# A change to a kernel

A Trainium2 kernel in raw Bass. Each change is traced through the code before it is run; then its result is given, and at the end why.

## The inputs

From the reference program:

~~~python
kernel_name = 'mk_xattn_seq_d4_seqx_r8_687a22'
~~~

The reference program's inputs, by name, type and shape:

~~~text
x: float32 [4, 256, 256]
ctx_2048: float32 [4, 64, 256]
mask_BxS2_ik0: int32 [4, 64]
mask_BxS2_bf1: bool [4, 64]
L0_xattn_q_w: float32 [256, 256]
L0_xattn_q_b: float32 [256]
L0_xattn_kv_w: float32 [256, 512]
L0_xattn_kv_b: float32 [512]
L0_xattn_out_w: float32 [256, 256]
L0_xattn_out_b: float32 [256]
L0_xattn_postnorm_w: float32 [256]
L0_xattn_mlp_w1: float32 [256, 1024]
L0_xattn_mlp_b1: float32 [1024]
L0_xattn_mlp_w2: float32 [1024, 256]
L0_xattn_mlp_b2: float32 [256]
L1_xattn_ln1_scale: float32 [256]
L1_xattn_ln1_offset: float32 [256]
L1_xattn_wq1: float32 [256, 2048]
L1_xattn_bq1: float32 [2048]
L1_xattn_wk1: float32 [256, 2048]
L1_xattn_bk1: float32 [2048]
L1_xattn_wv1: float32 [256, 2048]
L1_xattn_bv1: float32 [2048]
L1_xattn_wo1: float32 [2048, 256]
L1_xattn_bo1: float32 [256]
L1_xattn_bias_k1: float32 [1, 1, 16, 128]
L1_xattn_bias_v1: float32 [1, 1, 16, 128]
L1_xattn_ln2_scale: float32 [256]
L1_xattn_ln2_offset: float32 [256]
L1_xattn_wq2: float32 [256, 2048]
L1_xattn_bq2: float32 [2048]
L1_xattn_wk2: float32 [256, 2048]
L1_xattn_bk2: float32 [2048]
L1_xattn_wv2: float32 [256, 2048]
L1_xattn_bv2: float32 [2048]
L1_xattn_wo2: float32 [2048, 256]
L1_xattn_bo2: float32 [256]
L1_xattn_bias_k2: float32 [1, 1, 16, 128]
L1_xattn_bias_v2: float32 [1, 1, 16, 128]
L1_xattn_ln_mlp_scale: float32 [256]
L1_xattn_ln_mlp_offset: float32 [256]
L1_xattn_w_fc1: float32 [256, 1024]
L1_xattn_b_fc1: float32 [1024]
L1_xattn_w_fc2: float32 [1024, 256]
L1_xattn_b_fc2: float32 [256]
L2_xattn_ln1_w: float32 [256]
L2_xattn_ln1_b: float32 [256]
L2_xattn_q_w: float32 [256, 256]
L2_xattn_q_b: float32 [256]
L2_xattn_k_w: float32 [256, 256]
L2_xattn_k_b: float32 [256]
L2_xattn_v_w: float32 [256, 256]
L2_xattn_v_b: float32 [256]
L2_xattn_cproj_w: float32 [256, 256]
L2_xattn_cproj_b: float32 [256]
L2_xattn_ln2_w: float32 [256]
L2_xattn_ln2_b: float32 [256]
L2_xattn_fc_w: float32 [256, 1024]
L2_xattn_fc_b: float32 [1024]
L2_xattn_proj_w: float32 [1024, 256]
L2_xattn_proj_b: float32 [256]
L3_xattn_ln1_scale: float32 [256]
L3_xattn_ln1_offset: float32 [256]
L3_xattn_wq1: float32 [256, 2048]
L3_xattn_bq1: float32 [2048]
L3_xattn_wk1: float32 [256, 2048]
L3_xattn_bk1: float32 [2048]
L3_xattn_wv1: float32 [256, 2048]
L3_xattn_bv1: float32 [2048]
L3_xattn_wo1: float32 [2048, 256]
L3_xattn_bo1: float32 [256]
L3_xattn_bias_k1: float32 [1, 1, 16, 128]
L3_xattn_bias_v1: float32 [1, 1, 16, 128]
L3_xattn_ln2_scale: float32 [256]
L3_xattn_ln2_offset: float32 [256]
L3_xattn_wq2: float32 [256, 2048]
L3_xattn_bq2: float32 [2048]
L3_xattn_wk2: float32 [256, 2048]
L3_xattn_bk2: float32 [2048]
L3_xattn_wv2: float32 [256, 2048]
L3_xattn_bv2: float32 [2048]
L3_xattn_wo2: float32 [2048, 256]
L3_xattn_bo2: float32 [256]
L3_xattn_bias_k2: float32 [1, 1, 16, 128]
L3_xattn_bias_v2: float32 [1, 1, 16, 128]
L3_xattn_ln_mlp_scale: float32 [256]
L3_xattn_ln_mlp_offset: float32 [256]
L3_xattn_w_fc1: float32 [256, 1024]
L3_xattn_b_fc1: float32 [1024]
L3_xattn_w_fc2: float32 [1024, 256]
L3_xattn_b_fc2: float32 [256]
~~~

## The kernel

This version passes the check below. Parts that the changes do not touch are left out, as marked.

~~~python
import numpy as np
from contextlib import ExitStack
import concourse.bass as bass
from concourse import mybir
F32 = mybir.dt.float32
F32R = mybir.dt.float32r
I32 = mybir.dt.int32
U8 = mybir.dt.uint8
ACT = mybir.ActivationFunctionType
ALU = mybir.AluOpType
AX = mybir.AxisListType
P = 128
D = 256
DH = D // P
B = 4
S = 256
C = 64
TOK = B * S
TILES = TOK // P
H = 16
PAIRS = H // 2
HD = 16
# ... lines 23 to 25 left out
KEYS0 = S + C
VO = HD + 1
MASKED = -1.0e30
# ... lines 29 to 31 left out
COLS = {}
def _col(name, n):
    COLS[name] = (sum(w for _, w in COLS.values()), n)
for _l, _i in ATTN:
    _col(f"{_l}_bq{_i}", 2 * H)
    for _v in ("bk", "bv", "bias_k"):
        _col(f"{_l}_{_v}{_i}", H)
    _col(f"{_l}_ln{_i}_scale", DH)
    _col(f"{_l}_ln{_i}_offset", DH)
for _l in ("L1", "L3"):
# ... lines 42 to 52 stand in the diff
_col("L2_ln1_w", DH)
_col("L2_ln1_b", DH)
_col("L2_q_b", 4)
_col("L2_k_b", 4)
_col("L2_v_b", DH)
_col("L2_ln2_w", DH)
_col("L2_ln2_b", DH)
_col("L2_fc_b", FT)
_col("zero", DH)
# ... lines 62 to 79 left out
def build(nc, t):
    ctx = ExitStack()
    with ctx:
        def sb(name, shape, dt=F32):
            return ctx.enter_context(nc.sbuf_tensor(name, shape, dt))
# ... lines 85 to 91 stand in the diff
        ident = sb("ident", [P, P])
        perm = sb("perm", [VO, VO])
        ones = sb("ones", [2, P])
# ... lines 95 to 117 stand in the diff
        Ab = sb("Ab", [P, DH, 2, H])
        cb = sb("cb", [2, 2, PAIRS, 4, C], F32R)
        cbb = sb("cbb", [2, 2, H], F32R)
        cb_round = sb("cb_round", [2, B * C + 1], F32R)
# ... lines 122 to 147 left out
        qT2 = arena[:, 4096:5120].rearrange("p (k m n) -> p k m n", k=2, m=4)
        on = arena[:, 5120:5632].rearrange("p (k n) -> p k n", k=2)
        oT = sb("oT", [P, 2, DH, P])
        hid = arena[:, 0:4096].rearrange("p (k f n) -> p k f n", k=2, f=FT)
        ps = ctx.enter_context(nc.psum_tensor("ps", [P, 8, 512], F32))
# ... lines 153 to 159 stand in the diff
        in_ring = [sem(f"in_ring{i}") for i in range(RING)]
        stored = sem("stored")
        pool_set = sem("pool_set")
        consts_ready = sem("consts_ready")
        mask_ready = sem("mask_ready")
        ones_ready = sem("ones_ready")
        xb_ready = sem("xb_ready")
        proj_ps = sem("proj_ps")
        proj_act = sem("proj_act")
        proj_dve = sem("proj_dve")
        s0_ps = sem("s0_ps")
# ... lines 171 to 178 stand in the diff
        t0_ps = sem("t0_ps")
        pt0_act = sem("pt0_act")
        pt0_dve = sem("pt0_dve")
        kv_ps = sem("kv_ps")
# ... lines 183 to 209 left out
        rows_done = sem("rows_done")
# ... lines 211 to 215 left out
        oT_ready = sem("oT_ready")
# ... lines 217 to 225 left out
        def col(name, i=0, n=1):
            at = COLS[name][0] + i
            return cols[:, at:at + n]
# ... lines 229 to 241 left out
        NJ = len(JOBS)
        NJ0 = NJ - 8
        def act_jobs(n):
            return (n + 1) // 2
        OUT0 = 2 * PAIRS + 4
        block = ctx.enter_context(nc.Block())
# ... lines 248 to 261 stand in the diff
            sp.dma_start(brow[:, :, :], t["brow"]).then_inc(in_w0, 16)
            def load_mlp(l):
                if l > 0:
                    sp.wait_ge(rows_done, rows_before(f"M{l - 1}") + B)
                sp.dma_start(w1[:, :, :], t["w1"][l]).then_inc(in_mlp, 16)
                sp.dma_start(w2[:, :, :], t["w2"][l]).then_inc(in_mlp, 16)
            def load_keys(a):
                if a > 0:
                    sp.wait_ge(vwb_ps, 2 * a - 1)
                sp.dma_start(bvz[:, :, :], t["bvz"][a]).then_inc(in_bv, 16)
                for h in range(H):
                    n = a * H + h
                    if n >= RING:
                        sp.wait_ge(head_used, n - RING + 1)
                    sp.dma_start(ring[:, n % RING, :], t["heads"][a, h]).then_inc(in_ring[n % RING], 16)
# ... lines 277 to 280 left out
            sp.wait_ge(head_used, 2 * H)
            sp.dma_start(wp2, t["wp2"]).then_inc(in_l2, 16)
            sp.dma_start(vw2, t["vw2"]).then_inc(in_l2, 16)
            load_mlp(2)
            sp.wait_ge(rows_done, rows_before("M2"))
# ... lines 286 to 288 left out
            for b in range(B):
                sp.wait_ge(rows_done, rows_before("M3") + b + 1)
                sp.dma_start(t["out"][b], x[:, 2 * b:2 * b + 2, :]).then_inc(stored, 16)
            sp.wait_ge(stored, 16 * B)
        @block.gpsimd
        def _(pool):
# ... lines 295 to 297 left out
            g.memset(ones[:, :], 1.0).then_inc(pool_set, 1)
            g.memset(e16[:, :], 0.0).then_inc(pool_set, 1)
            g.memset(e16q[:, :], 0.0).then_inc(pool_set, 1)
            g.memset(e48[:, :], 0.0).then_inc(pool_set, 1)
# ... lines 302 to 314 left out
            g.memset(e16[:, HD:VO], 1.0).then_inc(pool_set, 1)
            g.memset(e16q[:, :].rearrange("p (q r) -> p q r", q=4)[:, :, HD:HD + 1], 1.0).then_inc(pool_set, 1)
            g.memset(e48[:, :].rearrange("p (q r) -> p q r", q=2)[:, :, 48:49], 1.0).then_inc(pool_set, 1)
            pool.wait_ge(pool_set, 16)
            g.memset(VC[0:C, :, :, 0, HD:VO], 1.0).then_inc(pool_set, 1)
            pool.wait_ge(pool_set, 17)
            g.memset(VC[C:P, :, :, 1, HD:VO], 1.0).then_inc(pool_set, 1)
            pool.wait_ge(pool_set, 18)
            g.memset(neg_half[:, :], -0.5).then_inc(consts_ready, 1)
# ... lines 324 to 359 stand in the diff
                g.tensor_tensor(rstd[:, k, 0:width], var[:, k, 0:width], neg_half[:, 0:width], ALU.pow)\
                    .then_inc(rstd_ready, 1)
            def first_norms(a):
                power(f"T{a}", 0, 1)
                power(f"T{a}", 1, 1)
            def tokens(a):
                for n in range(TILES):
                    k = n % 2
                    if n + 2 < TILES:
                        power(f"T{a}", n + 2, 1)
                    pool.wait_ge(rinv_ready, 8 * a + n + 1)
                    pm = prob[:, k, 0:H // 2 * C].rearrange("p (h c) -> p h c", c=C)
                    g.tensor_tensor(pm, pm, rinv[:, k, 0:H // 2].unsqueeze(2).broadcast_to([P, H // 2, C]), ALU.mult)
                    pb = prob[:, k, H * C:H * C + H]
                    g.tensor_tensor(pb, pb, rinv[:, k, :], ALU.mult).then_inc(p_ready, 1)
# ... lines 375 to 413 left out
        def _(pe):
            mm = nc.tensor.matmul
            def project(lo, hi):
                for n in range(lo, hi):
                    kind, l, i, j = JOBS[n]
                    if n >= 7:
                        pe.wait_ge(proj_act if (n - 7) % 2 == 0 else proj_dve, (n - 7) // 2 + 1)
                    o = ps[:, n % 7, :]
                    if kind == "kc":
# ... lines 423 to 429 stand in the diff
                            m = mm(o[:, 0:D], ctxD[:, d, i, :], w[:, d, :], start=(d == 0), stop=(d == 1))
                        m.then_inc(proj_ps, 1)
                    else:
                        rows = kinT[:, :, i // 2, C + (i % 2) * P:C + (i % 2 + 1) * P]
                        for d in range(DH):
# ... lines 435 to 457 stand in the diff
                    pe.wait_ge(kq_ready, 2 * pair + 2)
                    if n >= 2:
                        pe.wait_ge(p0_ready, n - 1)
                    for e in range(2):
                        j = 2 * u + e
                        q = KQ[C * e:C * e + C, pair % 3, 1, u * P:(u + 1) * P]
                        kc = KQ[C * e:C * e + C, pair % 3, 0, 0:C]
                        lat = KQ[C * e:C * e + C, pair % 3, 0, C:KEYS0]
                        if e == 0:
                            mm(ps[:, j, 0:S], q, lat, start=True, stop=True)
                            mm(ps[:, j, S:KEYS0], q, kc, start=True, stop=True)
                        else:
                            last = mm(ps[:, j, 0:KEYS0], q, KQ[C * e:C * e + C, pair % 3, 0, :], start=True, stop=True)
                    last.then_inc(s0_ps, 1)
# ... lines 472 to 480 left out
                def values(n):
                    pair, b, r, u = pair_of(n)
# ... lines 483 to 488 left out
                    mm(o, pT[:, k, 2, :], VC[:, b, r, :, :].rearrange("p e c -> p (e c)"), start=True, stop=False)
                    for e in range(2):
                        for v in range(2):
                            last = mm(o[:, e * VO:(e + 1) * VO], pT[:, k, 3 * e + v, :], V0[:, 2 * b + v, 2 * r + e, :],
                                      start=False, stop=(e == 1 and v == 1))
                    last.then_inc(pv0_ps, 1)
                def output_turn(g):
                    pe.wait_ge(pv0_used, 2 * PAIRS * (g // 2 + 1))
                    for d in range(DH):
                        last = nc.tensor.transpose(ps[:, 7, d * P:(d + 1) * P], on0[:, g, d * P:(d + 1) * P], ident[:, :])
                    last.then_inc(oT_ps, 1)
                def output(g):
                    k = g % 2
                    pe.wait_ge(oT_ready, g + 1)
# ... lines 503 to 536 stand in the diff
                    output(g)
            def heads_kv(a, h):
                n = a * H + h
# ... lines 540 to 544 left out
                for d in range(DH):
                    mm(ps[:, k, 0:B * C], w[:, d * P:(d + 1) * P], ctxT[:, 0, d, :], start=(d == 0), stop=(d == 1))
                for d in range(DH):
                    last = mm(ps[:, k, 256:512], w[:, 256 + d * P:256 + (d + 1) * P], ctxT[:, h % 2, d, :],
# ... lines 549 to 558 left out
            def keys(a, seq):
                l, i = ATTN[a]
                def products(h):
# ... lines 562 to 569 left out
                    mm(ps[0:2, 4, 0:B * C + 1], col(f"{l}_bq{i}", 2 * h, 2), KT[:, k, :], start=True, stop=True).then_inc(a_ps, 1)
                    pe.wait_ge(v_ready, n + 1)
                    if h == 0:
                        pe.wait_ge(rows_done, rows_before(f"T{a}"))
# ... lines 574 to 582 left out
                    mm(ps[0:VO, 7, 0:D], bvz[:, h, :], w[:, 768:1024], start=(h == 0), stop=False).then_inc(head_used, 1)
# ... lines 584 to 591 left out
                mm(ps[0:VO, 7, 0:D], e16[:, :], bo[:, a, :], start=False, stop=True).then_inc(vwb_ps, 1)
            def tokens(a, seq):
                base = seq * TILES
                pe.wait_ge(a_ready, H * (a + 1))
                pe.wait_ge(ones_ready, 1)
                def odd_bias_rows():
# ... lines 598 to 600 left out
                    mm(ps[0:VO, 6, 0:D], perm[:, :], VWb[:, 0, :], start=True, stop=True).then_inc(vwb_ps, 1)
                def scores(g):
# ... lines 603 to 606 left out
                    for half in range(2):
# ... lines 608 to 610 left out
                        cols_of = slice(4 * half, 4 * half + 4)
# ... lines 612 to 622 left out
                    mm(ps[:, 2, 0:H], ones_r[:, :], cbb[:, b % 2, :], start=False, stop=True).then_inc(s_ps, 1)
# ... lines 624 to 635 left out
                def output(g):
                    n, k, b = base + g, g % 2, g // 2
                    pe.wait_ge(pT_act, n + 1)
                    pe.wait_ge(pT_dve, 8 * a + g + 1)
                    if g == 0:
                        pe.wait_ge(vwb_ready, 2 * a + 2)
                    if g >= 1:
                        pe.wait_ge(rows_done, rows_before(f"T{a}") + g)
                    for c in range(PAIRS):
                        mm(ps[:, 6, 0:D], pT[:, k, c, :], VW[:, b, c, :], start=(c == 0), stop=False)
                    mm(ps[:, 6, 0:D], pT[0:VO, k, 8, :], VWb[:, b % 2, :], start=False, stop=True).then_inc(o_ps, 1)
# ... lines 647 to 661 left out
            def attend2(seq):
                base = seq * TILES
                pe.wait_ge(rows_done, rows_before("L2"))
                pe.wait_ge(in_l2, 32)
                project(NJ0, NJ)
                pe.wait_ge(proj_act, act_jobs(NJ))
                pe.wait_ge(proj_dve, NJ // 2)
# ... lines 669 to 693 left out
                def values(g):
                    n, k, b = base + g, g % 2, g // 2
                    pe.wait_ge(pT_act, n + 1)
                    for r in range(PAIRS):
                        at = 256 + r % 4 * 2 * VO
# ... lines 699 to 701 left out
                def output(g):
                    pe.wait_ge(oT_ready, TILES + g + 1)
                    for d in range(DH):
                        last = mm(ps[:, 3, 256:512], oT[:, g % 2, d, :], vw2[:, 1, d, :], start=(d == 0), stop=(d == 1))
                    last.then_inc(o_ps, 1)
                def turns(gz, go):
                    if 1 <= gz <= TILES:
                        pe.wait_ge(h_ready, base + gz)
                    if 1 <= go <= TILES:
                        pe.wait_ge(oT_ready, TILES + go)
# ... lines 712 to 726 left out
                for i in range(TILES + 3):
# ... lines 728 to 731 left out
                    if i >= 4:
                        pe.wait_ge(rows_done, rows_before("L2") + i - 3)
# ... lines 734 to 745 left out
            def mlp(l):
# ... lines 747 to 768 left out
                def down(b):
                    k = b % 2
                    pe.wait_ge(hid_ready, (base + b + 1) * FT)
                    if b >= 1:
                        pe.wait_ge(rows_done, rows_before(f"M{l}") + b)
                    for u in range(2):
                        for f in range(FT):
                            last = mm(ps[:, 5 + u, 0:D], hid[:, k, f, u * P:(u + 1) * P], w2[:, f, :],
# ... lines 777 to 779 left out
                pe.wait_ge(rows_done, rows_before(f"M{l}"))
                for i in range(B + 1):
                    if i < B:
                        up(i)
                    elif l % 2 == 0:
                        pe.wait_ge(hid_ready, (base + B - 1) * FT + 4)
                        heads_kv(l, 0)
                        heads_kv(l, 1)
                    if i + 1 < B:
# ... lines 789 to 798 stand in the diff
            tokens(0, 0)
            keys(1, 1)
            tokens(1, 1)
# ... lines 802 to 809 left out
        def job_out(eng, copy, n):
            kind, l, i, j = JOBS[n]
            o = ps[:, n % 7, :]
            pre = "L0" if l == 0 else "L2"
            if kind == "kc":
                return copy(KC[:, i, :], o[:, 0:B * C], col(f"{pre}_k_b", i))
            if kind == "v0":
                return copy(V0[:, i, :, 0:HD], o[:, 0:D].rearrange("p (h c) -> p h c", h=H), None)
            ov = o[:, 0:D].rearrange("p (r e c) -> p r e c", r=PAIRS, e=2)
            copy(VC[0:C, i, :, 0, 0:HD], ov[0:C, :, 0, :], None)
            return copy(VC[C:P, i, :, 1, 0:HD], ov[C:P, :, 1, :], None)
        @block.scalar
        def _(act):
            a_ = nc.scalar.activation
            def copy(out, in_, bias):
# ... lines 825 to 843 stand in the diff
                    act.wait_ge(t0_ps, n - 1)
                for e in range(2):
                    j = 2 * (n % 2) + e
                    last = a_(prob[:, n % 2, e * KEYS0:(e + 1) * KEYS0], ps[:, j, 0:KEYS0], ACT.Exp,
                              bias=nb[:, n % 2, 1, e:e + 1], scale=1.0 / HD)
                last.then_inc(p0_ready, 1)
            def copy0(n):
# ... lines 851 to 854 left out
                a_(pT[:, k, 3:5, :], ps[:, 5, 0:2 * P].rearrange("p (c n) -> p c n", c=2), ACT.Copy).then_inc(pt0_act, 1)
            def turned_o(n, bias, at):
                k = n % 2
                act.wait_ge(oT_ps, n + 1)
                for d in range(DH):
# ... lines 860 to 869 stand in the diff
                if 2 <= i < N + 2:
# ... lines 871 to 876 stand in the diff
                k = n % 2
                act.wait_ge(zT_ps, n + 1)
                for d in range(DH):
                    last = a_(hT[:, k, d, 0:P], ps[:, bank, d * P:(d + 1) * P], ACT.Identity,
                              scale=col(scale, d), bias=col(offset, d))
                last.then_inc(h_ready, 1)
            def mlp(l, scale, offset, bias, gelu):
                base = l * B
                def turned(b):
                    k = b % 2
                    act.wait_ge(zmT_ps, base + b + 1)
                    for d in range(DH):
                        last = a_(hT[:, k, d, :], ps[:, 4, d * 256:(d + 1) * 256], ACT.Identity,
                                  scale=col(scale, d), bias=col(offset, d))
                    last.then_inc(hm_ready, 1)
                turned(0)
                for b in range(B):
                    if b >= 2:
                        act.wait_ge(f2_ps, base + b - 1)
                    for f in range(FT):
                        if f % 2 == 0:
                            act.wait_ge(f1_ps, (base + b) * FT + f + 2)
                        a_(hid[:, b % 2, f, :], ps[:, f // 2, (f % 2) * 256:(f % 2 + 1) * 256], gelu,
                           bias=col(bias, f)).then_inc(hid_ready, 1)
# ... lines 901 to 924 left out
            def tokens(a, seq):
                base = seq * TILES
                l, i = ATTN[a]
                for g in range(TILES + 1):
                    if g >= 1:
                        n, k = base + g - 1, (g - 1) % 2
                        act.wait_ge(pT_ps, n + 1)
                        a_(pT[:, k, 0:4, :], ps[:, 3, :].rearrange("p (c n) -> p c n", c=4), ACT.Copy).then_inc(pT_act, 1)
                    if g + 1 < TILES:
                        scaled(base + g + 1, f"{l}_ln{i}_scale", f"{l}_ln{i}_offset")
                    if g < TILES:
                        n, k = base + g, g % 2
                        act.wait_ge(sub_half, 8 * a + g + 1)
                        a_(prob[:, k, 0:HALF], prob[:, k, 0:HALF], ACT.Exp, scale=float(HK) ** -0.5).then_inc(e_half, 1)
# ... lines 939 to 941 left out
            def attend2(seq):
                base = seq * TILES
                for n in range(NJ0, NJ, 2):
                    act.wait_ge(proj_ps, n + 1)
                    job_out(act, copy, n).then_inc(proj_act, 1)
# ... lines 947 to 981 left out
        def _(dve):
            v = nc.vector
            steps = [0]
            def link(ins):
                steps[0] += 1
                ins.then_inc(dve_step, 1)
                dve.wait_ge(dve_step, steps[0])
            def copy(out, in_, bias):
# ... lines 990 to 1005 stand in the diff
                    dve.wait_ge(p0_ready, n - 1)
                j = 2 * (n % 2)
                link(v.tensor_reduce(nb[:, n % 2, 0, :], ps[:, j:j + 2, 0:KEYS0], AX.X, ALU.max))
                v.tensor_scalar(nb[:, n % 2, 1, :], nb[:, n % 2, 0, :], -1.0 / HD, None, ALU.mult).then_inc(nb_ready, 1)
# ... lines 1010 to 1015 left out
            def normal0(n):
                pair, k = n // 2, n % 2
                b, r = pair // PAIRS, pair % PAIRS
                dve.wait_ge(pv0_ps, n + 1)
                o = ps[:, 6, 0:2 * VO].rearrange("p (h c) -> p h c", h=2)
                link(v.reciprocal(rinv[:, k, 0:2], o[:, :, HD]))
                v.tensor_tensor(on0[:, 2 * b + k, 2 * HD * r:2 * HD * (r + 1)].rearrange("p (h c) -> p h c", h=2),
                                o[:, :, 0:HD], rinv[:, k, 0:2].unsqueeze(2).broadcast_to([P, 2, HD]), ALU.mult)\
                    .then_inc(pv0_used, 1)
            def rows0(g):
                dve.wait_ge(o_ps, g + 1)
                dve.wait_ge(xb_ready, g + 1)
                v.tensor_tensor(x0[:, g, :], ps[:, 7, 256:512], x0[:, g, :], ALU.add).then_inc(rows_done, 1)
            N = TILES * PAIRS
            for i in range(N + 4):
                if i < N:
                    max0(i)
                if i >= 4:
# ... lines 1034 to 1039 stand in the diff
                if rms:
                    link(v.tensor_tensor_reduce(sq[:, :], src, src, 1.0 / D, 0.0, ALU.mult, ALU.add, mv[:, k, u, 1:2]))
                else:
                    link(v.bn_stats(stat[:, k, u, :], src))
                    link(v.bn_aggr(mv[:, k, u, :], stat[:, k, u, :]))
                return v.tensor_scalar(var[:, k, u:u + 1], mv[:, k, u, 1:2], 1e-6 if rms else 1e-5, None, ALU.add)
            def normalise(dst, src, k, u, rms):
                if rms:
                    return v.tensor_scalar(dst, src, rstd[:, k, u:u + 1], None, ALU.mult)
                return v.tensor_scalar(dst, src, mv[:, k, u, 0:1], rstd[:, k, u:u + 1], ALU.subtract, ALU.mult)
            def mlp_spread(l, b):
                src, rms = (x0, True) if l == 0 else (x, False)
# ... lines 1052 to 1063 left out
            def mlp(l):
                base = l * B
                dve.wait_ge(rows_done, rows_before(f"M{l}"))
                mlp_spread(l, 1)
                mlp_z(l, 1)
                for b in range(B):
# ... lines 1070 to 1072 left out
                    if l == 1 and b == B - 1:
                        dve.wait_ge(zmT_ps, base + B)
                        dve.wait_ge(rows_done, rows_before("M1") + B // 2 + 1)
# ... lines 1076 to 1078 left out
                    v.tensor_tensor(x[:, 2 * b:2 * b + 2, :], ps[:, 5:7, 0:D], x[:, 2 * b:2 * b + 2, :], ALU.add)\
                        .then_inc(rows_done, 1)
# ... lines 1081 to 1087 left out
            def keys(a, seq):
                dve.wait_ge(rows_done, rows_before(f"T{a}"))
# ... lines 1090 to 1092 left out
                for h in range(H):
# ... lines 1094 to 1102 left out
                    def parts(dst, lo, hi, fold):
                        return v.scalar_tensor_tensor(dst, fold(ps[0:2, 4, lo:hi]), cols[0:2, CBP:CBP + 1],
                                                      fold(cb_round[:, lo:hi].bitcast(F32)), ALU.mult, ALU.add)
# ... lines 1106 to 1108 left out
                    for e in range(2):
                        at = h ^ e
# ... lines 1111 to 1126 left out
            def tokens(a, seq):
                base = seq * TILES
                for g in range(TILES + 1):
# ... lines 1130 to 1133 left out
                    if g == TILES and a % 2 == 1:
                        dve.wait_ge(rows_done, rows_before(f"T{a}") + 2)
# ... lines 1136 to 1147 left out
                    if g < TILES:
# ... lines 1149 to 1157 left out
                        v.tensor_tensor(pm[0], main[0], of(mx2, 0), ALU.subtract).then_inc(sub_half, 1)
                        v.tensor_tensor(pm[1], main[1], of(mx2, 1), ALU.subtract)
                        v.tensor_tensor(pb, ps[:, 2, 0:H], mx2[:, k, :], ALU.subtract).then_inc(s_used, 1)
# ... lines 1161 to 1170 left out
                        v.tensor_tensor(pm[1], pm[1], of(rinv, 1), ALU.mult).then_inc(p_half, 1)
                    if g >= 1:
                        dve.wait_ge(o_ps, TILES + base + g)
                        v.tensor_tensor(x[:, g - 1, :], ps[:, 6, 0:D], x[:, g - 1, :], ALU.add).then_inc(rows_done, 1)
            def attend2(seq):
                base = seq * TILES
                dve.wait_ge(rows_done, rows_before("L2"))
                for n in range(NJ0 + 1, NJ, 2):
                    dve.wait_ge(proj_ps, n + 1)
                    job_out(dve, copy, n).then_inc(proj_dve, 1)
# ... lines 1181 to 1185 left out
                def values(g):
# ... lines 1187 to 1191 left out
                    v.tensor_tensor(on[:, k, :].rearrange("p (q h c) -> p q h c", q=2, h=PAIRS), o[:, :, :, 0:HD],
                                    rk.unsqueeze(3).broadcast_to([P, 2, PAIRS, HD]), ALU.mult).then_inc(on_ready, 1)
                tile_z("L2", base + 2, 2)
                queries(0)
                for i in range(TILES + 3):
# ... lines 1197 to 1208 left out
                    if i == TILES:
                        dve.wait_ge(rows_done, rows_before("L2") + 2)
# ... lines 1211 to 1213 left out
                    if i >= 3:
# ... lines 1215 to 1217 left out
                        v.tensor_tensor(x[:, g, :], ps[:, 3, 256:512], x[:, g, :], ALU.add).then_inc(rows_done, 1)
# ... lines 1219 to 1225 left out
            dve.wait_ge(rows_done, 2)
# ... lines 1227 to 1242 left out
            mlp(3)
def _halves(w):
    return np.ascontiguousarray(np.asarray(w).reshape(-1, P, w.shape[-1]).transpose(1, 0, 2))
def _padded(w):
# ... lines 1247 to 1264 stand in the diff
    out[:, HD] = row16
    return out.reshape(4, P).T
def _layout(i):
    i = {k.replace("_xattn_", "_"): np.asarray(v) for k, v in i.items()}
    f = np.float32
    kvw = i["L0_kv_w"].reshape(D, D, 2)
    kvb = i["L0_kv_b"].reshape(D, 2)
    kin = np.concatenate([i["ctx_2048"], i["x"]], axis=1)
    kinT = _halves(np.ascontiguousarray(kin.reshape(B * KEYS0, D).T)).reshape(P, DH, B, KEYS0)
    cT = np.ascontiguousarray(i["ctx_2048"].reshape(B * C, D).T)
    cTs = np.ascontiguousarray(cT.reshape(D, 2, 2, C)[:, :, ::-1].reshape(D, B * C))
    cD = np.repeat(cT.reshape(D, B, 1, C), 2, axis=2).reshape(D, B * 2 * C)
    cols = np.zeros((P, NCOLS), f)
    for name, (at, n) in COLS.items():
        if name == "zero":
            continue
# ... lines 1281 to 1296 stand in the diff
            v = _padded_bias(i[name], 1.0)
        elif name == "L2_k_b":
            v = _padded_bias(i[name], 0.0)
        else:
            v = i[name].reshape(n, P).T
        cols[:, at:at + n] = v
    brow = np.stack([i[r] for r in ROWS])
    heads = np.zeros((4, H, P, WIDTH), f)
    bvz = np.zeros((4, P, H, VO), f)
    for a, (l, k) in enumerate(ATTN):
        wk = i[f"{l}_wk{k}"].reshape(DH, P, H, HK).transpose(2, 1, 0, 3).reshape(H, P, D)
        wv = i[f"{l}_wv{k}"].reshape(DH, P, H, HK).transpose(2, 1, 0, 3).reshape(H, P, D)
        wqT = i[f"{l}_wq{k}"].T.reshape(H, HK, D)
        wo = i[f"{l}_wo{k}"].reshape(H, HK, D)
        heads[a] = np.concatenate([wk, wv, wqT, wo], axis=2)
        bv = i[f"{l}_bias_v{k}"].reshape(H, HK)
        for h in range(H):
            bvz[a, :, h, h] = bv[h]
    return {
        "ctxT": np.stack([_halves(cT), _halves(cTs)], axis=1),
        "ctxD": _halves(cD).reshape(P, DH, B, 2 * C),
        "kinT": kinT,
        "x": np.ascontiguousarray(i["x"].reshape(TILES, P, D).transpose(1, 0, 2)),
        "cols": cols,
# ... lines 1321 to 1328 stand in the diff
        "vw2": np.stack([_halves(i["L2_v_w"]), _halves(i["L2_cproj_w"])], axis=1),
        "brow": brow,
        "w1": np.stack([_halves(i[k]) for k in ("L0_mlp_w1", "L1_w_fc1", "L2_fc_w", "L3_w_fc1")]),
        "w2": np.stack([_halves(i[k]) for k in ("L0_mlp_w2", "L1_w_fc2", "L2_proj_w", "L3_w_fc2")]),
# ... lines 1333 to 1335 left out
def kernel(**inputs):
    import concourse.bacc as bacc
    from concourse.bass_utils import run_bass_kernel_spmd
    nc = bacc.Bacc("TRN2", target_bir_lowering=False, num_devices=1)
    arrays, t = {}, {}
    for name, a in _layout(inputs).items():
# ... lines 1342 to 1347 stand in the diff
    build(nc, t)
    r = run_bass_kernel_spmd(nc, [arrays], core_ids=[0])
    return r.results[0]["out_0_dram"]
~~~

## The check

Each version is built for the chip and then run in the instruction-level simulator with its race detector on. The run must end, and the outputs must be finite and agree with the reference within bounds. A version can fail by a data race, a semaphore race, a deadlock, NaN or inf, wrong values, a read of memory that it has not written, or a refusal by the build. The simulator fills memory that was never written with NaN and refuses most reads of bytes that still belong to an earlier tile.

## Change 1, to the kernel above

~~~diff
--- before.py
+++ after.py
@@ -42,11 +42,10 @@
     _col(f"{_l}_ln_mlp_scale", DH)
     _col(f"{_l}_ln_mlp_offset", DH)
     _col(f"{_l}_b_fc1", FT)
-_col("L0_q_b", PAIRS)
-_col("L0_k_b", PAIRS)
+_col("L0_q_b", DH)
+_col("L0_k_b", DH)
 _col("cb_parts", 2)
-_col("q_parts", 2)
-_col("k_parts", 2)
+_col("row48", 1)
 _col("L0_v_b", DH)
 _col("L0_postnorm_w", DH)
 _col("L0_mlp_b1", FT)
@@ -85,7 +84,6 @@
         def sem(name):
             return ctx.enter_context(nc.semaphore(name))
         x = sb("x", [P, TILES, D])
-        x0 = sb("x0", [P, TILES, D])
         ctxT = sb("ctxT", [P, 2, DH, B * C])
         cols = sb("cols", [P, NCOLS])
         brow = sb("brow", [P, len(ROWS), D])
@@ -95,23 +93,25 @@
         ones_r = sb("ones_r", [2, P], F32R)
         e16 = sb("e16", [1, VO])
         e16q = sb("e16q", [1, P])
-        e48 = sb("e48", [1, P])
-        mask_i = sb("mask_i", [1, B * C], I32)
+        e48 = sb("e48", [P, P])
+        mask_i = sb("mask_i", [P, B * C], I32)
         mask_u = sb("mask_u", [1, B * C], U8)
-        mask = sb("mask", [1, 2, B * C])
+        mask = sb("mask", [P, 2, B * C])
         arena = sb("arena", [P, 16384])
         A = arena[:, 0:8192].rearrange("p (d g r s k) -> p d g r s k", d=DH, g=2, r=PAIRS, s=4)
         VW = arena[:, 8192:16384].rearrange("p (b r n) -> p b r n", b=B, r=PAIRS)
         on0 = arena[:, 0:2048].rearrange("p (t n) -> p t n", t=TILES)
         kinT = arena[:, 2048:4608].rearrange("p (d b n) -> p d b n", d=DH, b=B)
-        ws0 = arena[:, 4608:8704].rearrange("p (d w r n) -> p d w r n", d=DH, w=2, r=PAIRS)
+        w0 = arena[:, 4608:5632].rearrange("p (w d n) -> p w d n", w=2, d=DH)
         V0 = arena[:, 8704:8704 + TILES * H * VO].rearrange("p (t h c) -> p t h c", t=TILES, h=H)
         vw0 = arena[:, 10880:10880 + DH * D].rearrange("p (d n) -> p d n", d=DH)
         ow0 = arena[:, 11392:11392 + DH * D].rearrange("p (d n) -> p d n", d=DH)
+        copies_f = arena[:, 11904:12416].rearrange("p (w c n) -> p w c n", w=2, c=2)
+        x0 = arena[:, 12416:14464].rearrange("p (t n) -> p t n", t=TILES)
+        HL = sb("HL", [P, DH, 2, KEYS0 + S], F32R)
+        copies = sb("copies", [P, 2, 2, P], F32R)
         KQ = sb("KQ", [P, 3, 2, KEYS0], F32R)
         kq_full = sb("kq_full", [P, 2, KEYS0])
-        kq_round = sb("kq_round", [P, 2, KEYS0], F32R)
-        kq_rest = sb("kq_rest", [P, 2, KEYS0])
         KC = arena[:, 5632:6656].rearrange("p (m n) -> p m n", m=4)
         VC = sb("VC", [P, B, PAIRS, 2, VO])
         ctxD = sb("ctxD", [P, DH, B, 2 * C])
@@ -153,7 +153,7 @@
         in_vec = sem("in_vec")
         in_act = sem("in_act")
         in_w0 = sem("in_w0")
-        in_ws = sem("in_ws")
+        in_base = sem("in_base")
         in_mlp = sem("in_mlp")
         in_bv = sem("in_bv")
         in_l2 = sem("in_l2")
@@ -171,8 +171,11 @@
         nb_ready = sem("nb_ready")
         p0_ready = sem("p0_ready")
         kq_ps = sem("kq_ps")
-        kq_copied = sem("kq_copied")
-        kq_step = sem("kq_step")
+        base_ps = sem("base_ps")
+        base_copied = sem("base_copied")
+        hl_step = sem("hl_step")
+        hl_ready = sem("hl_ready")
+        copies_ready = sem("copies_ready")
         kq_ready = sem("kq_ready")
         pv0_ps = sem("pv0_ps")
         pv0_used = sem("pv0_used")
@@ -248,14 +251,16 @@
         MLPS = {"M0": ("L0", 0), "M1": ("L1", 1), "M2": ("L2", 2), "M3": ("L3", 3)}
         @block.sync
         def _(sp):
-            sp.dma_start(ctxD[:, :, :, :], t["ctxD"]).then_inc(in_act, 16)
-            sp.dma_start(kinT, t["kinT"]).then_inc(in_act, 16)
-            sp.dma_start(vw0, t["vw0"]).then_inc(in_act, 16)
+            sp.dma_start(w0, t["w0"]).then_inc(in_base, 16)
+            sp.dma_start(kinT[:, :, 0, :], t["kinT"][:, :, 0, :]).then_inc(in_base, 16)
             sp.dma_start(cols[:, :], t["cols"]).then_inc(in_vec, 16)
+            sp.dma_start(copies_f, t["copies"]).then_inc(in_vec, 16)
             sp.dma_start(mask_i[:, :], t["mask_i"]).then_inc(in_vec, 16)
             sp.dma_start(mask_u[:, :], t["mask_u"]).then_inc(in_vec, 16)
             sp.dma_start(bo[:, :, :], t["bo"]).then_inc(in_vec, 16)
-            sp.dma_start(ws0, t["ws0"]).then_inc(in_ws, 16)
+            sp.dma_start(vw0, t["vw0"]).then_inc(in_act, 16)
+            sp.dma_start(ctxD[:, :, :, :], t["ctxD"]).then_inc(in_act, 16)
+            sp.dma_start(kinT[:, :, 1:B, :], t["kinT"][:, :, 1:B, :]).then_inc(in_act, 16)
             sp.dma_start(ctxT[:, :, :, :], t["ctxT"]).then_inc(in_w0, 16)
             sp.dma_start(ow0, t["ow0"]).then_inc(in_w0, 16)
             sp.dma_start(x[:, :, :], t["x"]).then_inc(in_w0, 16)
@@ -324,36 +329,19 @@
             pool.wait_ge(consts_ready, 1)
             def add_row(dst, n, name):
                 g.tensor_tensor(dst[:, n, :], x[:, n, :], brow[:, ROWS.index(name), :], ALU.add).then_inc(xb_ready, 1)
-            pool.wait_ge(in_vec, 64)
+            pool.wait_ge(in_vec, 80)
             def keys(a, heads):
                 for h in heads:
                     n = a * H + h
                     if n >= 2:
                         pool.wait_ge(a_ps, n - 1)
                     else:
-                        pool.wait_ge(in_vec, 64)
+                        pool.wait_ge(in_vec, 80)
                     l, i = ATTN[a]
                     g.tensor_copy(KT[:, n % 2, B * C:B * C + 1], col(f"{l}_bias_k{i}", h)).then_inc(kb_ready, 1)
-            def parts(n):
-                pair, w, k = n // 2, n % 2, n % 2
-                width = S if w else KEYS0
-                pat = "q_parts" if w else "k_parts"
-                full = kq_full[:, k, 0:width]
-                pool.wait_ge(kq_copied, n + 1)
-                g.tensor_scalar(kq_round[:, k, 0:width], full, col(pat, 1), None, ALU.mult).then_inc(kq_step, 1)
-                g.tensor_scalar(kq_rest[:, k, 0:width], full, col(pat, 0), None, ALU.mult).then_inc(kq_step, 1)
-                pool.wait_ge(kq_step, 2 * n + 2)
-                if pair >= 3:
-                    pool.wait_ge(s0_ps, 2 * (pair - 3) + 2)
-                g.tensor_tensor(KQ[:, pair % 3, w, 0:width], kq_rest[:, k, 0:width],
-                                kq_round[:, k, 0:width].bitcast(F32), ALU.add).then_inc(kq_ready, 1)
-            for n in range(4):
-                parts(n)
             pool.wait_ge(in_w0, 16 * 4)
             for n in range(TILES):
                 add_row(x0, n, "L0_out_b")
-            for n in range(4, 2 * B * PAIRS):
-                parts(n)
             def power(phase, i, width):
                 n, k = norms_before(phase) + i, i % 2
                 pool.wait_ge(var_ready, n + 1)
@@ -423,7 +411,7 @@
                         for d in range(DH):
                             mm(o[:, 0:B * C], wp2[:, d, 512 + i * P:512 + (i + 1) * P], ctxT[:, 0, d, :],
                                start=(d == 0), stop=False)
-                        mm(o[:, 0:B * C], e16q[:, :], mask[:, l, :], start=False, stop=True).then_inc(proj_ps, 1)
+                        mm(o[:, 0:B * C], e16q[:, :], mask[0:1, l, :], start=False, stop=True).then_inc(proj_ps, 1)
                     elif kind == "vc":
                         w = vw0 if l == 0 else vw2[:, 0, :, :]
                         for d in range(DH):
@@ -435,23 +423,29 @@
                             m = mm(o[:, 0:D], rows[:, d, :], vw0[:, d, :], start=(d == 0), stop=(d == 1))
                         m.then_inc(proj_ps, 1)
             def attend0():
-                pe.wait_ge(in_ws, 16)
                 N = TILES * PAIRS
                 def pair_of(n):
                     return n // 2, n // 2 // PAIRS, (n // 2) % PAIRS, n % 2
+                def base(t):
+                    b, m, w = t // 4, t // 2 % 2, t % 2
+                    width = S if w else KEYS0
+                    for d in range(DH):
+                        last = mm(ps[:, 7, 0:width], w0[:, w, d, m * P:(m + 1) * P], kinT[:, d, b, KEYS0 - width:KEYS0],
+                                  start=(d == 0), stop=(d == 1))
+                    last.then_inc(base_ps, 1)
                 def spread(n):
                     pair, w = n // 2, n % 2
                     b, r = pair // PAIRS, pair % PAIRS
-                    if n >= 1:
-                        pe.wait_ge(kq_copied, n)
-                    for d in range(DH):
-                        if w == 0:
-                            mm(ps[:, 7, 0:KEYS0], ws0[:, d, 1, r, :], kinT[:, d, b, :], start=(d == 0), stop=False)
-                        else:
-                            last = mm(ps[:, 7, 0:S], ws0[:, d, 0, r, :], kinT[:, d, b, C:KEYS0],
-                                      start=(d == 0), stop=(d == 1))
+                    m, at = r // 4, slice(32 * (r % 4), 32 * (r % 4) + 32)
+                    cols_of = slice(KEYS0, KEYS0 + S) if w else slice(0, KEYS0)
+                    width = S if w else KEYS0
+                    pe.wait_ge(hl_ready, 4 * b + 2 * m + w + 1)
+                    for c in range(2):
+                        last = mm(ps[:, 7, 0:width], copies[at, w, c, :], HL[at, m, c, cols_of],
+                                  start=(c == 0), stop=(c == 1 and w == 1))
                     if w == 0:
-                        last = mm(ps[:, 7, 0:C], e48[:, :], mask[:, 0, b * C:(b + 1) * C], start=False, stop=True)
+                        one = slice(at.start, at.start + 1)
+                        last = mm(ps[:, 7, 0:C], e48[one, :], mask[one, 0, b * C:(b + 1) * C], start=False, stop=True)
                     last.then_inc(kq_ps, 1)
                 def scores(n):
                     pair, b, r, u = pair_of(n)
@@ -503,34 +497,53 @@
                     for d in range(DH):
                         last = mm(ps[:, 7, 256:512], oT[:, k, d, :], ow0[:, d, :], start=(d == 0), stop=(d == 1))
                     last.then_inc(o_ps, 1)
+                def bank7_read(i):
+                    step, b = i % (2 * PAIRS), (i - OUT0) // (2 * PAIRS)
+                    if i >= OUT0 and step in (4, 6):
+                        pe.wait_ge(oT_ready, 2 * b + (step - 4) // 2 + 1)
+                    elif i >= OUT0 and step in (5, 7):
+                        pe.wait_ge(rows_done, 2 * b + (step - 4) // 2 + 1)
+                    elif 8 <= step < 12 and i // (2 * PAIRS) + 1 < B:
+                        pe.wait_ge(base_copied, 4 * (i // (2 * PAIRS) + 1) + step - 8 + 1)
+                    else:
+                        pe.wait_ge(kq_ready, i + 5)
+                for t in range(4):
+                    if t >= 1:
+                        pe.wait_ge(base_copied, t)
+                    base(t)
+                    if t == 0:
+                        pe.wait_ge(in_act, 16 * 3)
+                        pe.wait_ge(consts_ready, 1)
+                        pe.wait_ge(mask_ready, 1)
+                        pe.wait_ge(copies_ready, 1)
+                    project(3 * t, 3 * t + 3)
+                pe.wait_ge(base_copied, 4)
                 for n in range(4):
+                    if n >= 1:
+                        pe.wait_ge(kq_ready, n)
                     spread(n)
                 pe.wait_ge(proj_act, act_jobs(NJ0))
                 pe.wait_ge(proj_dve, NJ0 // 2)
                 for i in range(N + 3):
                     if i < N:
                         scores(i)
-                    if i + 4 < 2 * B * PAIRS:
-                        if i >= OUT0 and (i - OUT0) % (2 * PAIRS) in (2, 4):
-                            g = 2 * ((i - OUT0) // (2 * PAIRS)) + (i - OUT0) % (2 * PAIRS) // 2 - 1
-                            pe.wait_ge(rows_done, g + 1)
-                        if i >= OUT0 and (i - OUT0) % (2 * PAIRS) in (1, 3):
-                            g = 2 * ((i - OUT0) // (2 * PAIRS)) + (i - OUT0) % (2 * PAIRS) // 2
-                            pe.wait_ge(oT_ready, g + 1)
+                    if i + 4 < N:
+                        if i == 0:
+                            pe.wait_ge(kq_ready, 4)
+                        else:
+                            bank7_read(i - 1)
                         spread(i + 4)
                     if 2 <= i < N + 2:
                         turn(i - 2)
                     if i >= 3:
                         values(i - 3)
-                    if i >= OUT0 and i < N:
-                        step = (i - OUT0) % (2 * PAIRS)
-                        g = 2 * ((i - OUT0) // (2 * PAIRS)) + step // 2
-                        if step in (0, 2):
-                            pe.wait_ge(kq_copied, min(i + 5, 2 * B * PAIRS))
-                            output_turn(g)
-                        if step in (1, 3):
-                            pe.wait_ge(kq_copied, min(i + 5, 2 * B * PAIRS))
-                            output(g)
+                    step, b = i % (2 * PAIRS), (i - OUT0) // (2 * PAIRS)
+                    if i >= OUT0 and 4 <= step < 8:
+                        pe.wait_ge(kq_ready, i + 5)
+                        (output_turn if step % 2 == 0 else output)(2 * b + (step - 4) // 2)
+                    if 8 <= step < 12 and i // (2 * PAIRS) + 1 < B:
+                        pe.wait_ge(kq_ready, i + 5)
+                        base(4 * (i // (2 * PAIRS) + 1) + step - 8)
                 for g in (TILES - 2, TILES - 1):
                     pe.wait_ge(rows_done, g)
                     output_turn(g)
@@ -789,10 +802,7 @@
                         turn(i + 1)
                     if i >= 1:
                         down(i - 1)
-            pe.wait_ge(in_act, 16 * 3)
-            pe.wait_ge(consts_ready, 1)
-            pe.wait_ge(mask_ready, 1)
-            project(0, NJ0)
+            pe.wait_ge(in_base, 32)
             attend0()
             mlp(0)
             keys(0, 0)
@@ -825,19 +835,23 @@
                 if bias is None:
                     return a_(out, in_, ACT.Copy)
                 return a_(out, in_, ACT.Identity, bias=bias)
-            act.wait_ge(in_vec, 64)
-            act.wait_ge(consts_ready, 1)
-            for n in range(0, NJ0, 2):
-                act.wait_ge(proj_ps, n + 1)
-                job_out(act, copy, n).then_inc(proj_act, 1)
+            act.wait_ge(in_vec, 80)
+            def base0(t):
+                m, w = t // 2 % 2, t % 2
+                width = S if w else KEYS0
+                act.wait_ge(base_ps, t + 1)
+                if t >= 2:
+                    act.wait_ge(hl_ready, t - 1)
+                a_(kq_full[:, t % 2, 0:width], ps[:, 7, 0:width], ACT.Identity,
+                   bias=col("L0_q_b" if w else "L0_k_b", m)).then_inc(base_copied, 1)
             def spread0(n):
                 pair, w = n // 2, n % 2
                 width = S if w else KEYS0
                 act.wait_ge(kq_ps, n + 1)
-                if n >= 2:
-                    act.wait_ge(kq_ready, n - 1)
-                a_(kq_full[:, n % 2, 0:width], ps[:, 7, 0:width], ACT.Identity,
-                   bias=col("L0_q_b" if w else "L0_k_b", pair % PAIRS)).then_inc(kq_copied, 1)
+                if pair >= 3:
+                    act.wait_ge(s0_ps, 2 * (pair - 3) + 2)
+                a_(KQ[:, pair % 3, w, 0:width], ps[:, 7, 0:width], ACT.Identity,
+                   bias=col("row48") if w else col("zero")).then_inc(kq_ready, 1)
             def exp0(n):
                 act.wait_ge(nb_ready, n + 1)
                 if n >= 2:
@@ -860,10 +874,18 @@
                     last = a_(oT[:, k, d, :], ps[:, 7, at + d * P:at + (d + 1) * P], ACT.Identity, bias=col(bias, d))
                 last.then_inc(oT_ready, 1)
             N = TILES * PAIRS
+            for t in range(4):
+                base0(t)
+                if t == 0:
+                    act.wait_ge(consts_ready, 1)
+                for n in range(3 * t, 3 * t + 3):
+                    if n % 2 == 0:
+                        act.wait_ge(proj_ps, n + 1)
+                        job_out(act, copy, n).then_inc(proj_act, 1)
             for n in range(4):
                 spread0(n)
             for i in range(N + 3):
-                if i + 4 < 2 * B * PAIRS:
+                if i + 4 < N:
                     spread0(i + 4)
                 if i < N:
                     exp0(i)
@@ -871,6 +893,9 @@
                     copy0(i - 2)
                 if OUT0 <= i < N and (i - OUT0) % (2 * PAIRS) in (0, 2):
                     turned_o(2 * ((i - OUT0) // (2 * PAIRS)) + (i - OUT0) % (2 * PAIRS) // 2, "L0_v_b", 0)
+                step, b = i % (2 * PAIRS), i // (2 * PAIRS) + 1
+                if 8 <= step < 12 and b < B:
+                    base0(4 * b + step - 8)
             turned_o(TILES - 2, "L0_v_b", 0)
             turned_o(TILES - 1, "L0_v_b", 0)
             def scaled(n, scale, offset, bank=7):
@@ -990,16 +1015,32 @@
                 if bias is None:
                     return v.tensor_copy(out, in_)
                 return v.tensor_scalar(out, in_, bias, None, ALU.add)
-            dve.wait_ge(in_vec, 64)
+            dve.wait_ge(in_vec, 80)
+            v.tensor_copy(copies[:, :, :, :], copies_f).then_inc(copies_ready, 1)
             link(v.tensor_copy(mask[:, 0, :], mask_i[:, :]))
             link(v.tensor_scalar(mask[:, 0, :], mask[:, 0, :], 0.0, MASKED, ALU.is_equal, ALU.mult))
-            link(v.tensor_copy(mask[:, 1, :], mask_u[:, :]))
-            v.tensor_scalar(mask[:, 1, :], mask[:, 1, :], 0.0, MASKED, ALU.is_equal, ALU.mult).then_inc(mask_ready, 1)
-            dve.wait_ge(consts_ready, 1)
-            v.tensor_copy(ones_r[:, :], ones[:, :]).then_inc(ones_ready, 1)
-            for n in range(1, NJ0, 2):
-                dve.wait_ge(proj_ps, n + 1)
-                job_out(dve, copy, n).then_inc(proj_dve, 1)
+            link(v.tensor_copy(mask[0:1, 1, :], mask_u[:, :]))
+            v.tensor_scalar(mask[0:1, 1, :], mask[0:1, 1, :], 0.0, MASKED, ALU.is_equal, ALU.mult).then_inc(mask_ready, 1)
+            def split0(t):
+                b, m, w = t // 4, t // 2 % 2, t % 2
+                width = S if w else KEYS0
+                at = slice(KEYS0, KEYS0 + S) if w else slice(0, KEYS0)
+                dve.wait_ge(base_copied, t + 1)
+                if b >= 1:
+                    dve.wait_ge(kq_ps, 2 * (PAIRS * (b - 1) + 4 * m + 3) + w + 1)
+                full = kq_full[:, t % 2, 0:width]
+                v.tensor_copy(HL[:, m, 0, at], full).then_inc(hl_step, 1)
+                dve.wait_ge(hl_step, t + 1)
+                v.tensor_tensor(HL[:, m, 1, at], full, HL[:, m, 0, at].bitcast(F32), ALU.subtract).then_inc(hl_ready, 1)
+            for t in range(4):
+                split0(t)
+                if t == 0:
+                    dve.wait_ge(consts_ready, 1)
+                    v.tensor_copy(ones_r[:, :], ones[:, :]).then_inc(ones_ready, 1)
+                for n in range(3 * t, 3 * t + 3):
+                    if n % 2 == 1:
+                        dve.wait_ge(proj_ps, n + 1)
+                        job_out(dve, copy, n).then_inc(proj_dve, 1)
             def max0(n):
                 dve.wait_ge(s0_ps, n + 1)
                 if n >= 2:
@@ -1034,6 +1075,9 @@
                     normal0(i - 4)
                 if 2 <= i < N + 2:
                     copy0(i - 2)
+                step, b = (i - 1) % (2 * PAIRS), (i - 1) // (2 * PAIRS) + 1
+                if 8 <= step < 12 and b < B:
+                    split0(4 * b + step - 8)
                 if OUT0 <= i < N and (i - OUT0) % (2 * PAIRS) in (1, 3):
                     rows0(2 * ((i - OUT0) // (2 * PAIRS)) + (i - OUT0) % (2 * PAIRS) // 2)
             def spread(src, k, u, rms):
@@ -1247,18 +1291,14 @@
     out = np.zeros((w.shape[0], H, 32), w.dtype)
     out[:, :, :HD] = w.reshape(w.shape[0], H, HD)
     return out.reshape(w.shape[0], H * 32)
-def _spread(w):
-    out = np.zeros((w.shape[0], H, 4, HD), w.dtype)
-    out[:, :, :3] = w.reshape(w.shape[0], H, 1, HD)
-    return out.reshape(w.shape[0], H * 4 * HD)
-def _spread_bias(v, row48):
-    out = np.zeros((H, 4, HD), v.dtype)
-    out[:, :3] = v.reshape(H, 1, HD)
-    out[:, 3, 0] = row48
-    return out.reshape(PAIRS, P).T
-def _parts(blocks):
-    one = np.repeat([(1.0, -1.0) if b == "L" else (0.0, 1.0) for b in blocks], HD, axis=0)
-    return np.tile(one, (2, 1)).astype(np.float32)
+def _copies():
+    out = np.zeros((4, 2, HD, 2, 2, 2, 4, HD), np.float32)
+    for w, blocks in enumerate(("HLH", "HHL")):
+        for j, part in enumerate(blocks):
+            for e in range(2):
+                for c in range(HD):
+                    out[:, e, c, w, "HL".index(part), e, j, c] = 1.0
+    return out.reshape(P, 2, 2, P)
 def _padded_bias(v, row16):
     out = np.zeros((H, 32), v.dtype)
     out[:, :HD] = v.reshape(H, HD)
@@ -1281,16 +1321,13 @@
         if name == "cb_parts":
             v = np.zeros((P, 2), f)
             v[0:2] = ((0.0, 1.0), (1.0, -1.0))
-        elif name == "q_parts":
-            v = _parts("HHLH")
-        elif name == "k_parts":
-            v = _parts("HLHH")
+        elif name == "row48":
+            v = np.zeros((P, 1), f)
+            v[48::C] = 1.0
         elif "_bq" in name:
             v = np.repeat(i[name].reshape(H, P), 2, axis=0).T
         elif name == "L0_k_b":
-            v = _spread_bias(kvb[:, 0], 0.0)
-        elif name == "L0_q_b":
-            v = _spread_bias(i[name], 1.0)
+            v = kvb[:, 0].reshape(n, P).T
         elif name == "L0_v_b":
             v = kvb[:, 1].reshape(n, P).T
         elif name == "L2_q_b":
@@ -1321,8 +1358,8 @@
         "mask_i": i["mask_BxS2_ik0"].reshape(1, B * C),
         "mask_u": np.ascontiguousarray(i["mask_BxS2_bf1"]).view(np.uint8).reshape(1, B * C),
         "bo": np.stack([i[f"{l}_bo{k}"] for l, k in ATTN])[None],
-        "ws0": np.stack([_halves(_spread(i["L0_q_w"])), _halves(_spread(kvw[:, :, 0]))], axis=2)
-        .reshape(P, DH, 2, PAIRS, P),
+        "w0": np.stack([_halves(np.ascontiguousarray(kvw[:, :, 0])), _halves(i["L0_q_w"])], axis=1),
+        "copies": _copies(),
         "vw0": _halves(np.ascontiguousarray(kvw[:, :, 1])),
         "ow0": _halves(i["L0_out_w"]),
         "wp2": _halves(np.concatenate([_padded(i["L2_q_w"]), _padded(i["L2_k_w"])], axis=1)),
@@ -1342,6 +1379,7 @@
         a = np.ascontiguousarray(a)
         arrays[f"in_{name}_dram"] = a
         t[name] = nc.dram_tensor(f"in_{name}_dram", a.shape, mybir.dt.from_np(a.dtype), kind="ExternalInput").ap()
+    t["mask_i"] = t["mask_i"].broadcast_to([P, B * C])
     t["brow"] = t["brow"].unsqueeze(0).broadcast_to([P, len(ROWS), D])
     out = nc.dram_tensor("out_0_dram", (B, S, D), F32, kind="ExternalOutput").ap()
     t["out"] = [out[b].rearrange("(u p) n -> p u n", p=P) for b in range(B)]
~~~

### Trace

1. Hunks in order.
- COLS: L0_q_b and L0_k_b shrink to 2 columns each; `row48` is added, the parts columns go.
- Buffers: x0 moves into the arena at 12416:14464. w0 sits at 4608:5632 and copies_f at 11904:12416. HL and copies are new, kq_round and kq_rest go. e48, mask_i and mask become P rows.
- Semaphores: in_base, base_ps, base_copied, hl_step, hl_ready and copies_ready come in; in_ws, kq_copied and kq_step go.
- SP loads are regrouped and Pool's `parts` is removed.
- PE gains `base`, a new `spread`, `bank7_read`, and projections interleaved in threes.
- ACT gains `base0`; its `spread0` now writes KQ.
- DVE gains copies and `split0`.
- Host layout: w0, copies, biases and the mask_i broadcast.

2. Arena. on0 0:2048, kinT 2048:4608 (2·4·320 = 2560), w0 4608:5632 (1024), KC 5632:6656, V0 8704:10880, vw0 to 11392, ow0 to 11904, copies_f to 12416 (512), x0 to 14464 (2048). All are disjoint. VW covers x0, but the first product for VW in `keys` is preceded on PE by `pe.wait_ge(rows_done, rows_before(f"T{a}"))`. The DVE reads of x0 in mlp(0) precede those increments. The VW writers stand in left-out lines, and nothing printed puts one earlier.

3. Space: added HL 2·2·576·4 = 9216 and copies 2048. Removed x0 8192, kq_round and kq_rest 5120, cols 60. The total falls by 2108 bytes, since the one-row tensors already reserved all partitions.

4. Load counts. in_base has two DMAs and PE waits 32. in_vec has five (cols, copies, mask_i, mask_u, bo) and all printed waits say 80. in_act has vw0, ctxD and kinT 1:B, and the wait is 48. in_w0 keeps four. Every wait takes a full total, which is what the Trainium skill's DMA page requires for landed data.

5. Are the mathematics kept? `base(t)` computes 128 features of half m. Pair r has features 32·(r%4) of half r//4, matching `at`. `_copies` rows are (r%4, e, c), columns (e, j, c). K blocks HLH and Q blocks HHL give HH + LH + HL. Block 3 is zero. Q rows 48 and 112 get 1 from `v[48::C]`, and K rows 48 and 112 get the mask through `e48[one]`. Biases are added at `base0`, before the split, with reshape(2, P).T. KQ receives H exactly and L as rounded. Values agree with the previous form.

6. Is each operand legal? copies and HL are both F32R with the same 32-row start. e48 and mask are both F32, one row, same start 0/32/64/96, which the Trainium skill's TensorE page lists as row tiles. All three matmuls of one spread share a row tile, so no two row tiles of one spread meet in bank 7. `e48` is memset whole by Pool before consts_ready, `mask[:, 0, :]` is written on 128 rows from the broadcast DMA, and mask row 1 is read only as `mask[0:1, l, :]`. All bytes have writers. PE waits consts_ready, mask_ready and copies_ready before the first spread.

7. The start. PE: base(0), jobs 0-2, base(1), jobs 3-5, base(2), jobs 6-8, base(3), jobs 9-11. The omitted JOBS list should give NJ0 = 4 vc + 8 v0 = 12. ACT: base0(0), jobs 0, 2; base0(1), job 4; base0(2) with hl_ready 1, jobs 6, 8; base0(3) with hl_ready 2, job 10. DVE: split 0, job 1; split 1, jobs 3, 5; split 2, job 7; split 3, jobs 9, 11. Job 8 needs DVE job 1, and job 10 needs DVE job 3, after split 1 and base_copied 2. No cycle forms. Each base waits `base_copied` t for bank 7, and spread 0 waits 4.

8. kq_full reuse: base0(t) waits hl_ready t-1, meaning split(t-2) has finished. Inside split, H increments hl_step and DVE waits t+1 before reading it. This same-engine hazard is therefore covered.

9. HL reuse: can batch 1's split overwrite what spreads still read? t=4 waits kq_ps 7 (spread 6, the last K of m=0). t=6 waits kq_ps 15 (spread 14) and t=7 waits 16 (spread 15). In the other direction spread 16 waits hl_ready 5, spread 17 waits 6 and spread 24 waits 7. Both directions are held.

10. KQ reuse: ACT waits s0_ps 2(pair-3)+2, so both scores of the older pair have completed. `scores` waits kq_ready 2·pair+2, counted only by ACT in order n.

11. Bank 7 in a middle trip. i=8: spread(12), then kq_ready 13, base(4). i=9: bank7_read(8) waits base_copied 5, spread(13), kq_ready 14, base(5). i=12: bank7_read(11) waits 8, then spread(16). i=20: spread(24), kq_ready 25, output_turn(0). i=21: oT_ready 1, spread(25), kq_ready 26, output(0). i=22: rows_done 1, spread(26), output_turn(1). i=23: oT_ready 2, then output(1). i=24: rows_done 2. ACT and DVE never read bank 7 together, because a new PE write waits for the previous reader.

12. Deadlock around i=8..12. ACT base0(6) at i=10 needs hl_ready 5, from DVE split0(4) at i=9. That trip needs scores(9), turn(7) and values(5), all issued by PE at i=9 or before. ACT base0(7) at i=11 needs split0(5) at DVE i=10, which needs turn(8). PE issues that in trip 10 after spread(14), held by base_copied 6 from ACT i=9. DVE split0(7) at i=12 needs spread(15) from PE i=11. The dependencies always point backwards.

13. The tail. Outputs in the loop fall at 20..23, 36..39 and 52..55, giving tiles 0..5; bases at 8..11, 24..27 and 40..43, giving t 4..15. The last spread is 63 at i=59, with bank7_read(58) waiting kq_ready 63. No wait exceeds 64. scores(63) waits 64, so output_turn(6) finds bank 7 read. Negative (i-1)%16 at DVE i=0 is 15 and does nothing.

14. x0 by Pool: add_row waits in_w0 64, and rows0(g) waits xb_ready g+1, with no other early writer in that range. `for t` shadows the dictionary only inside compute functions, whose printed lines issue no DMA.

15. No fault was found. The riskiest new access is the rewriting of HL while spreads read it, closed by `dve.wait_ge(kq_ps, ...)`; next is bank 7 sharing, closed by `bank7_read` and the kq_ready waits. What remains is the builder's treatment of 32-row F32R and one-row operands starting at partition 96. The forecast is a pass.

Verdict before the run: it passes the check (chance of passing: 82 in 100).

### Result

The version failed with a data race.

~~~text
RaceCondition: Single-core race (core 0)
READ(arena) without proper synchronization with prior op WRITE(arena) that updates in_w0 to 32, but this READ only waited on in_w0 >= 0. The prior op is SDMA packets on HWDGE queue of SP (qSPDynamicHW) engines 0,1,2,3,4,5,6,7,8,9,10,11,12,13,14,15 (#11 on engine 0).
Prior Instruction I-63 :  SP DMACopy out=[dt.float32@arena_set+11392:[[16384, 128], [1, 512]]] in=[dt.float32@in_ow0_dram_set:[[512, 128], [1, 512]]] queue=qSPDynamicHW mode=Copy oob_is_err=True cce_op=AluOpType.bypass single_packet=False ant_dge_precooked=True  update:S[in_w0]+=16
Current Instruction I-1276 :  PE Matmult wait:S[oT_ready]>=1 out=[dt.float32@ps_set+3840:[[4096, 128], [1, 256]]] in=[dt.float32@arena_set+11392:[[16384, 128], [1, 256]], dt.float32@oT_set:[[512, 128], [1, 128]]] start_tensor_calc=True stop_tensor_calc=False tile_size=(128, 128) tile_position=(0, 0) 
~~~

## Trying a fix

The message pairs SP's write of `ow0` (I-63, arena 11392, one of four DMAs on `in_w0`) with PE's read in `output(0)` (I-1276), which waits only `oT_ready` 1. Before the change Pool waited `in_w0` 64 and only then ran `parts(4)` onward; their `kq_ready` increments, awaited by PE in `scores`, carried that arrival. Change 1 removed `parts`, and `kq_ready` now comes from ACT's `spread0`, which never waits `in_w0`. The first printed chain back from Pool is `xb_ready` to `rows0` to `rows_done` 1, later than `output(0)`. PE therefore needs its own wait for the full total, 16 * 4. `output` is the earliest printed reader of that group on PE; `x0` has `xb_ready`, while `w0`, `kinT` and `vw0` have `in_base` and `in_act`.

~~~diff
--- before.py
+++ after.py
@@ -494,4 +494,5 @@
                 def output(g):
                     k = g % 2
+                    pe.wait_ge(in_w0, 16 * 4)
                     pe.wait_ge(oT_ready, g + 1)
                     for d in range(DH):
~~~

The wait stands before the matmuls that read `ow0`, and 64 is the total of ctxT, ow0, x and brow. SP issues these four before any printed wait of its own, so no deadlock should arise, and later outputs find the count reached. No space is added. The remaining risk is another order that Pool's removed `parts` carried into left-out lines, or a later fault hidden by this one. Chance of passing: 85 in 100.

The patched version passed the check.

The pass confirms that PE's missing order behind the `in_w0` loads was the fault and that no other check fails behind it; the patched version was not run on a chip. The patch cures it and keeps the whole change. The `oT_ready` wait still stands between the new wait and the matmuls, which takes nothing from the order. `output(0)` now also waits for `ctxT`, `x` and `brow`, because the group shares one semaphore. In later outputs the wait adds no order, so one wait before the score loop would also serve.

## Why change 1 failed

The rule comes from the Trainium skill's DMA page: only the full completion count shows that a load has landed. A reader is ordered after the load once it stands behind that wait itself or a chain of waits back to it. Before the change any score from pair 2 on carried it, long before `output(0)` at i = 21. A chip has the same hazard; the load is issued early, so a stale read is likely rare there (not run).

The trace in hindsight. The forecast of the trace was wrong. Step 4 is where it slipped: "Every wait takes a full total" checked the amounts of the waits that exist, and assumed that each reader of a loaded buffer stands behind one. Step 1 recorded "Pool's `parts` is removed", yet no step listed what that block had carried. Step 10 noted that `kq_ready` is "counted only by ACT" and used it only for order among the kq buffers. Step 14 named Pool's wait at 64, but followed it only to `x0` and `rows0`. Step 15 is false in "No fault was found" and in leaving only the builder's treatment of operands as a risk.

Step 11 walked over the failing instruction, "oT_ready 1, spread(25), kq_ready 26, output(0)", and asked only about bank 7. The operand `ow0[:, d, :]` in the printed `output`, searched back to `sp.dma_start(ow0, t["ow0"])`, would have shown no path. The byte sum of step 3 and the wait counts of steps 9 and 13 hold on recount, and the patched version left them as they were.

To carry over. When a change moves a semaphore's increments to another engine, list everything that the old incrementer had waited for, loads included, and find for each later access that relied on it a path that still exists.
